# A change to a kernel

A Trainium2 kernel in raw Bass for eight cores. Each change is traced through the code before it is run; then its result is given, and at the end why.

## The inputs

From the reference program:

~~~python
kernel_name = 'mk_macaron_d1_jaxref_r8_61f9f3'
~~~

The reference program's inputs, by name, type and shape, before any split over the cores:

~~~text
L0_attn_hidden_states: float32 [16, 256, 256]
L0_attn_W_in: float32 [256, 1064]
L0_attn_conv_w: float32 [544, 4]
L0_attn_conv_b: float32 [544]
L0_attn_A_log: float32 [8]
L0_attn_D_skip: float32 [8]
L0_attn_dt_bias: float32 [8]
L0_attn_norm_w: float32 [512]
L0_attn_W_out: float32 [512, 256]
L0_ffn_Wg: float32 [2, 256]
L0_ffn_W0a: float32 [512, 256]
L0_ffn_b0a: float32 [512]
L0_ffn_W0b: float32 [256, 512]
L0_ffn_b0b: float32 [256]
L0_ffn_W1a: float32 [512, 256]
L0_ffn_b1a: float32 [512]
L0_ffn_W1b: float32 [256, 512]
L0_ffn_b1b: float32 [256]
~~~

## The kernel

This version passes the check below. Parts that the changes do not touch are left out, as marked.

~~~python
from contextlib import ExitStack
import numpy as np
import concourse.bass as bass
from concourse import mybir
F32 = mybir.dt.float32
BF16 = mybir.dt.bfloat16
F32R = mybir.dt.float32r
ALU = mybir.AluOpType
ACT = mybir.ActivationFunctionType
NCORES = 8
P = 128
BATCH, SEQ, D = 16, 256, 256
NSEQ = BATCH // NCORES
TOKENS = NSEQ * SEQ
TPS = SEQ // P
NTILE = NSEQ * TPS
KD = D // P
FF = 512
NEXP = 2
HT = NEXP * FF // P
NPAIR = HT // 2
DI = 512
NQ = DI // P
NH, HD = 8, 64
NS = 16
TAPS = 4
EPS = 1e-5
TC = TPS * NH
C_ROW, DT_ROW = 32, 64
BC_ROWS = C_ROW + NS
W_BC, W_X, W_G, NWT = 0, 1, 1 + NQ, 1 + 2 * NQ
CONVS = 1 + NQ
Q_B0 = 0
Q_CW = Q_B0 + HT
Q_CB = Q_CW + CONVS * TAPS
Q_DS = Q_CB + CONVS
Q_NW = Q_DS + NQ
Q_DTB = Q_NW + NQ
Q_AL = Q_DTB + NH
Q_END = Q_AL + NH
K_ID = 0
K_TRI = K_ID + 4 * P
K_SUF = K_TRI + P
K_MASK = K_SUF + P
K_FIRST = K_MASK + P
K_END = K_FIRST + 1
A_LOW, A_HIGH = 60.0, 28.7
FAST = 200.0
SPLIT_BY_POOL = (6, 7)
MATRIX_BY_POOL = ((0, 0, 1), (0, 1, 0), (0, 1, 1), (1, 0, 1), (1, 1, 1))
Y_SPLIT_BY_DVE = ((1, 1),)
NORMED_BY_ACT = (3,)
def artanh_series(n):
    nodes = (1 + np.cos(np.pi * (2 * np.arange(n) + 1) / (2 * n))) / 18
    r = np.sqrt(nodes)
    return [float(c) for c in np.linalg.solve(np.vander(nodes, n, increasing=True), 2 * np.arctanh(r) / r)]
NBANK = 8
PSUM_FILLS = [
    [("T", 0), ("L1", 0, 1), ("L1", 0, 2), ("L2", 0, 0, 0), ("L1", 1, 3), ("BC", 0), ("DEC", 0, 0, 1), ("X", 1, 0)],
    [("L1", 0, 0), ("L1", 0, 3), ("L1", 1, 1), ("T", 2), ("DT", 0), ("L2", 1, 1, 1), ("G", 0, 0), ("SB", 1),
     ("SUM", 1), ("O", 0, 1), ("PX", 1, 0), ("HP", 1), ("O", 1, 0), ("L2", 2, 1, 1)],
    [("T", 1), ("L2", 0, 1, 1), ("L2", 1, 0, 0), ("X", 0, 1), ("PX", 0, 1), ("O", 0, 0), ("CPT", 1), ("Y", 1, 0),
     ("L1", 2, 3), ("L2", 2, 1, 0)],
    [("L2", 0, 1, 0), ("L2", 1, 1, 0), ("L2", 1, 0, 1), ("DEC", 0, 1, 1), ("DT", 1), ("X", 1, 1), ("PX", 1, 1),
     ("L1", 2, 0), ("L1", 2, 2), ("O", 1, 1), ("L2", 2, 0, 1), ("L1", 3, 3), ("L2", 3, 1, 1)],
    [("L1", 1, 0), ("L2", 0, 0, 1), ("L1", 1, 2), ("X", 0, 0), ("BC", 1), ("G", 1, 0), ("DEC", 1, 1, 1), ("L1", 2, 1),
     ("Y", 1, 1), ("MS", 1, 0), ("MS", 1, 1), ("L2", 2, 0, 0), ("L1", 3, 2), ("L2", 3, 0, 0)],
    [("SB", 0), ("G", 0, 1), ("CPT", 0), ("Y", 0, 0), ("MS", 0, 0), ("MS", 0, 1)],
    [("SUM", 0), ("DEC", 0, 1, 0), ("DEC", 1, 0, 1), ("DEC", 1, 0, 0), ("T", 4), ("L1", 3, 0), ("L2", 3, 0, 1)],
    [("T", 3), ("DEC", 0, 0, 0), ("PX", 0, 0), ("HP", 0), ("Y", 0, 1), ("G", 1, 1), ("DEC", 1, 1, 0), ("T", 5),
     ("L1", 3, 1), ("L2", 3, 1, 0)],
]
def psum_places():
    return {what: (b, before) for b, fills in enumerate(PSUM_FILLS) for before, what in enumerate(fills)}
WI_PARTS = [slice(KD * P * m, KD * P * n) for m, n in ((W_BC, W_X), (W_X, W_X + 2), (W_X + 2, W_G), (W_G, W_G + 2),
                                                       (W_G + 2, NWT))]
def macaron(nc, x, wa, wb, win, wout, params, consts, wg, bout, out):
    ctx = ExitStack()
    with ctx:
        def sb(name, cols, dt=F32):
            return ctx.enter_context(nc.sbuf_tensor(name, [P, cols], dt))
        def sem(name):
            return ctx.enter_context(nc.semaphore(name))
        X = sb("X", NTILE * D)[:, :].rearrange("p (n d) -> p n d", d=D)
        n_wa, n_wb, n_wi, n_wo = NPAIR * KD * 2 * P, HT * D, NWT * KD * P, NQ * D
        WA = [sb(f"wa_{part}", n_wa, F32R) for part in ("hi", "lo")]
        WB = [sb(f"wb_{part}", n_wb, F32R) for part in ("hi", "lo")]
        WI = [sb(f"wi_{part}", n_wi, F32R) for part in ("hi", "lo")]
        WO = [sb(f"wo_{part}", n_wo, F32R) for part in ("hi", "lo")]
        wa2 = [w[:, :].rearrange("p (m k n) -> p m k n", m=NPAIR, k=KD) for w in WA]
        wb2 = [w[:, :].rearrange("p (k n) -> p k n", k=HT) for w in WB]
        wi2 = [w[:, :].rearrange("p (m k n) -> p m k n", m=NWT, k=KD) for w in WI]
        wo2 = [w[:, :].rearrange("p (k n) -> p k n", k=NQ) for w in WO]
        prm = sb("prm", Q_END)
        cst = sb("cst", K_END)
        ident, ident4 = cst[:, K_ID:K_ID + P], cst[:, K_ID:K_ID + 4 * P]
        bo = sb("bo", NEXP * D)
        wgr = sb("wgr", NEXP * D)
        gprod = [wgr[:, D:2 * D], sb("gprod", D)[:, :]]
        ones = sb("ones", 1)
        stage_ab, stage_io = sb("stage_ab", n_wa + n_wb), sb("stage_io", n_wi + n_wo)
        st_wa, st_wb = stage_ab[:, 0:n_wa], stage_ab[:, n_wa:n_wa + n_wb]
        st_wi, st_wo = stage_io[:, 0:n_wi], stage_io[:, n_wi:n_wi + n_wo]
        def feature_major(place, at):
            return place[:, at:at + NQ * SEQ].rearrange("p (q n) -> p q n", q=NQ)
        n_f = NQ * SEQ
        xs = [feature_major(stage_ab, s * n_f) for s in range(NSEQ)]
        gs = [feature_major(stage_ab, (NSEQ + s) * n_f) for s in range(NSEQ)]
        xd = [feature_major(stage_io, s * n_f) for s in range(NSEQ)]
# ... lines 110 to 112 left out
        NORMS = 3 * NSEQ
# ... lines 114 to 118 left out
        NFF = 2 * NSEQ
# ... lines 120 to 139 left out
        M = [sb(f"M{c}", NH * P) for c in range(TPS)]
# ... lines 141 to 147 left out
        bank = [ctx.enter_context(nc.psum_tensor(f"bank{n}", [P, 512], F32)) for n in range(NBANK)]
# ... lines 149 to 151 left out
        fills_done = [0] * NBANK
        def fill(pe, *what):
            b, before = place[what]
            assert fills_done[b] == before
            fills_done[b] += 1
            if before:
                pe.wait_ge(free[b], before)
            return bank[b], full[b]
        def filling(*what):
            b, _ = place[what]
            return bank[b], full[b]
        def filled(eng, *what):
            b, before = place[what]
            eng.wait_ge(full[b], before + 1)
            return bank[b], free[b]
        def emptied(eng, *what):
            b, before = place[what]
            eng.wait_ge(free[b], before + 1)
        s_x = [sem(f"x_in{n}") for n in range(NTILE)]
        s_wa = [sem(f"wa_in{p}") for p in range(NPAIR)]
        s_wb = [sem(f"wb_in{e}") for e in range(NEXP)]
        s_wi, s_wo, s_prm, s_id, s_cst, s_bo, s_wg, s_out = (sem(n) for n in (
            "wi_in", "wo_in", "params_in", "identity_in", "consts_in", "biases_in", "gate_in", "stored"))
        wa_split, wi_split, wo_split = ([sem(f"{w}_{part}_done") for part in ("hi", "lo")] for w in ("wa", "wi", "wo"))
        wb_hi_done, wb_lo_done = sem("wb_hi_done"), [sem(f"wb_lo{e}_done") for e in range(NEXP)]
        ones_set, bias_set, gate_set, wo_scaled = (sem(n) for n in ("ones_set", "bias_set", "gate_set", "wo_scaled"))
        ln = {e: sem(f"norm_{e}") for e in ("bn", "mv", "veps", "rstd", "shift0", "shift", "xn", "xn_act", "xhi")}
        ff = {e: sem(f"ffn_{e}") for e in ("dot", "masks", "hhi", "hlo", "hlo_pool", "xb0", "xb1", "xb")}
        dt = {e: sem(f"dt_{e}") for e in ("rows", "av", "clip0", "clip1", "eA", "e", "step", "dA")}
        mx = {e: sem(f"mix_{e}") for e in (
            "acc", "tap", "bc", "silu", "xd", "bwcp", "m", "m_pool", "yg", "sq", "yhi", "ssq0", "ylo", "ylo_dve", "ssq", "yr")}
        def product(pe, dst, lhs, rhs, ks, low_rhs=None, begin=True, end=True):
            passes = [(k, a, b) for k in ks for a, b in ((0, 0), (0, 1), (1, 0))]
            if low_rhs:
                passes.sort(key=lambda kab: kab[2])
            for n, (k, a, b) in enumerate(passes):
                if low_rhs and b and not passes[n - 1][2]:
                    low_rhs()
                ins = pe.matmul(dst, lhs(a, k), rhs(b, k), start=begin and n == 0,
                                stop=end and n == len(passes) - 1)
            return ins
        def pool_start(g):
            g.memset(warm, 1.0).then_inc(ones_set, 1)
            g.memset(ones[:, :], 1.0).then_inc(ones_set, 1)
            g.memset(mhalf[:, :], -0.5).then_inc(ones_set, 1)
            g.memset(cpt[:, :], 0.0).then_inc(ones_set, 1)
        def pe_warm(pe, n):
            if n == 0:
                pe.wait_ge(ones_set, 1)
            pe.matmul(bank[NBANK - 1][:, 0:SEQ], warm[:, 0:P], warm, start=True, stop=True)
        def act_warm(a):
            a.wait_ge(ones_set, 2)
            a.activation(ssq[0][:, 0:1], ones[:, :], ACT.Gelu)
        def act_wa_hi(a, p):
            a.wait_ge(s_wa[p], 16)
            cols = slice(p * n_wa // NPAIR, (p + 1) * n_wa // NPAIR)
            a.activation(WA[0][:, cols], st_wa[:, cols], ACT.Copy).then_inc(wa_split[0], 1)
        def dve_wa_lo(v, p):
            v.wait_ge(wa_split[0], p + 1)
            cols = slice(p * n_wa // NPAIR, (p + 1) * n_wa // NPAIR)
            v.tensor_tensor(WA[1][:, cols], st_wa[:, cols], WA[0][:, cols].bitcast(F32),
                            ALU.subtract).then_inc(wa_split[1], 1)
        def act_wb_hi(a, n):
            a.wait_ge(s_wb[n // 2], 16)
            cols = slice(n * n_wb // 4, (n + 1) * n_wb // 4)
            a.activation(WB[0][:, cols], st_wb[:, cols], ACT.Copy).then_inc(wb_hi_done, 1)
        def wb_lo(eng, n):
            eng.wait_ge(wb_hi_done, n + 1)
            cols = slice(n * n_wb // 4, (n + 1) * n_wb // 4)
            eng.tensor_tensor(WB[1][:, cols], st_wb[:, cols], WB[0][:, cols].bitcast(F32),
                              ALU.subtract).then_inc(wb_lo_done[n // 2], 1)
        def act_wi_hi(a, n):
            a.wait_ge(s_wi, 16)
            cols = WI_PARTS[n]
            a.activation(WI[0][:, cols], st_wi[:, cols], ACT.Copy).then_inc(wi_split[0], 1)
        def pool_wi_lo(g, n):
            g.wait_ge(wi_split[0], n + 1)
            cols = WI_PARTS[n]
            g.tensor_tensor(WI[1][:, cols], st_wi[:, cols], WI[0][:, cols].bitcast(F32),
                            ALU.subtract).then_inc(wi_split[1], 1)
        def pool_wo_scale(g):
            g.wait_ge(s_prm, 16)
            g.wait_ge(s_wo, 16)
            w = st_wo.rearrange("p (q d) -> p q d", q=NQ)
            g.tensor_tensor(w, w, prm[:, Q_NW:Q_NW + NQ].unsqueeze(2).broadcast_to([P, NQ, D]), ALU.mult).then_inc(wo_scaled, 1)
        def act_wo_hi(a):
            a.wait_ge(wo_scaled, 1)
            for n in range(2):
                cols = slice(n * n_wo // 2, (n + 1) * n_wo // 2)
                ins = a.activation(WO[0][:, cols], st_wo[:, cols], ACT.Copy)
            ins.then_inc(wo_split[0], 1)
        def pool_wo_lo(g):
            g.wait_ge(wo_split[0], 1)
            g.tensor_tensor(WO[1][:, :], st_wo, WO[0][:, :].bitcast(F32), ALU.subtract).then_inc(wo_split[1], 1)
        def pool_gate(g):
            g.wait_ge(s_wg, 16)
            g.tensor_tensor(wgr[:, 0:D], wgr[:, 0:D], wgr[:, D:2 * D], ALU.subtract).then_inc(gate_set, 1)
        def pool_bias_rows(g):
            g.wait_ge(s_bo, 16)
            g.tensor_tensor(bo[:, 0:D], bo[:, 0:D], bo[:, D:2 * D], ALU.subtract).then_inc(bias_set, 1)
            g.wait_ge(bias_set, 1)
            g.tensor_scalar(bo[:, D:2 * D], bo[:, D:2 * D], 0.5, None, ALU.mult).then_inc(bias_set, 1)
        def dve_stats(v, n, t):
            layer, s = divmod(n, NSEQ)
            if layer == 0:
                v.wait_ge(s_x[s * TPS + t], 16)
            elif layer == 1:
                combined(v, s, t)
            else:
                emptied(v, "O", s, t)
            v.bn_stats(st6[:, n, t, :], X[:, s * TPS + t, :]).then_inc(ln["bn"], 1)
        def dve_moments(v, n):
            v.wait_ge(ln["bn"], (n + 1) * TPS)
            for t in range(TPS):
                ins = v.bn_aggr(mv[:, n, t, :], st6[:, n, t, :])
            ins.then_inc(ln["mv"], 1)
        def dve_veps(v, n):
            v.wait_ge(ln["mv"], n + 1)
            v.tensor_scalar(veps[:, n, :], mv[:, n, :, 1], EPS, None, ALU.add).then_inc(ln["veps"], 1)
        def pool_rstd(g, n):
            if n == 0:
                g.wait_ge(ones_set, 3)
            g.wait_ge(ln["veps"], n + 1)
            g.tensor_tensor(rstd[:, n, :], veps[:, n, :], mhalf[:, :], ALU.pow).then_inc(ln["rstd"], 1)
        def pool_shift(g, n):
            g.wait_ge(ln["rstd"], n + 1)
            g.tensor_tensor(veps[:, n, :], mv[:, n, :, 0], rstd[:, n, :], ALU.mult).then_inc(ln["shift0"], 1)
            g.wait_ge(ln["shift0"], len([m for m in NORMED_BY_ACT if m <= n]))
            g.tensor_scalar(veps[:, n, :], veps[:, n, :], -1.0, None, ALU.mult).then_inc(ln["shift"], 1)
        def act_normed(a, n):
            s = n % NSEQ
            a.wait_ge(ln["shift"], len([m for m in NORMED_BY_ACT if m <= n]))
            for t in range(TPS):
                a.activation(xn[s][:, t, :], X[:, s * TPS + t, :], ACT.Identity, bias=veps[:, n, t:t + 1],
                             scale=rstd[:, n, t:t + 1]).then_inc(ln["xn_act"], 1)
        def normed_there(eng, n, t):
            by_act = len([m for m in NORMED_BY_ACT if m <= n])
            if n in NORMED_BY_ACT:
                eng.wait_ge(ln["xn_act"], (by_act - 1) * TPS + t + 1)
            else:
                eng.wait_ge(ln["xn"], (n - by_act) * TPS + t + 1)
        def dve_normed(v, n):
            s = n % NSEQ
            v.wait_ge(ln["rstd"], n + 1)
            for t in range(TPS):
                v.tensor_scalar(xn[s][:, t, :], X[:, s * TPS + t, :], mv[:, n, t, 0:1], rstd[:, n, t:t + 1],
                                ALU.subtract, ALU.mult).then_inc(ln["xn"], 1)
        def pe_turn(pe, n):
            s = n % NSEQ
            dst, done = fill(pe, "T", n)
            if n == 0:
                pe.wait_ge(s_id, 16)
            for t in range(TPS):
                normed_there(pe, n, t)
                for k in range(KD):
                    ins = pe.transpose(dst[:, k * SEQ + t * P:k * SEQ + (t + 1) * P], xn[s][:, t, k * P:(k + 1) * P],
                                       ident)
            ins.then_inc(done, 1)
        def act_xt_hi(a, n):
            src, _ = filled(a, "T", n)
            a.activation(xt[n % NSEQ][0].rearrange("p k n -> p (k n)"), src[:, :], ACT.Copy).then_inc(ln["xhi"], 1)
        def dve_xt_lo(v, n):
            v.wait_ge(ln["xhi"], n + 1)
            src, done = filled(v, "T", n)
            v.tensor_tensor(xt[n % NSEQ][1].rearrange("p k n -> p (k n)"), src[:, :],
                            xt[n % NSEQ][0].rearrange("p k n -> p (k n)").bitcast(F32),
                            ALU.subtract).then_inc(done, 1)
        def pe_by_xt(pe, n, dst, lhs):
            return product(pe, dst, lhs, lambda a, k: xt[n % NSEQ][a][:, k, :], range(KD),
                           low_rhs=lambda: emptied(pe, "T", n))
        def dve_gate(v, j):
            f, s = divmod(j, NSEQ)
            if j == 0:
                v.wait_ge(gate_set, 1)
            else:
                v.wait_ge(ff["dot"], j)
            normed_there(v, 2 * f * NSEQ + s, TPS - 1)
            for t in range(TPS):
                ins = v.scalar_tensor_tensor(out=gprod[t], in0=xn[s][:, t, :], scalar=1.0, in1=wgr[:, 0:D],
                                             op0=ALU.mult, op1=ALU.mult, accum_out=gdot[:, j, t:t + 1])
            ins.then_inc(ff["dot"], 1)
        def dve_masks(v, j):
            v.wait_ge(ff["dot"], j + 1)
            v.tensor_scalar(m0h[:, j, :], gdot[:, j, :], 0.0, 0.5, ALU.is_ge, ALU.mult)
            v.tensor_scalar(m1h[:, j, :], gdot[:, j, :], 0.0, 0.5, ALU.is_lt, ALU.mult).then_inc(ff["masks"], 1)
        def pe_first(pe, j, p):
            f, s = divmod(j, NSEQ)
            dst, done = fill(pe, "L1", j, p)
            norm = 2 * f * NSEQ + s
            pe.wait_ge(ln["xhi"], norm + 1)
            if j < NSEQ:
                pe.wait_ge(wa_split[1], p + 1)
            for m in range(2):
                ins = pe_by_xt(pe, norm, dst[:, m * SEQ:(m + 1) * SEQ], lambda a, k: wa2[a][:, p, k, m * P:(m + 1) * P])
            ins.then_inc(done, 1)
        def act_hidden(a, j, p):
            n = j * NPAIR + p
            src, done = filled(a, "L1", j, p)
            if j == 0:
                a.wait_ge(s_prm, 16)
            if n >= 2:
                hidden_split(a, n - 2)
            func = ACT.Gelu if p < NPAIR // NEXP else ACT.Relu
            for m in range(2):
                ins = a.activation(hidf[n % 2][:, m, :], src[:, m * SEQ:(m + 1) * SEQ], func,
                                   bias=prm[:, Q_B0 + 2 * p + m:Q_B0 + 2 * p + m + 1])
            ins.then_inc(done, 1)
        def act_hidden_hi(a, j, p):
            n = j * NPAIR + p
            emptied(a, "L1", j, p)
            a.activation(hid[j % NSEQ][0][:, 2 * p:2 * p + 2, :], hidf[n % 2], ACT.Copy).then_inc(ff["hhi"], 1)
        def hidden_lo(eng, j, p):
            n = j * NPAIR + p
            eng.wait_ge(ff["hhi"], n + 1)
            done = ff["hlo_pool"] if n in SPLIT_BY_POOL else ff["hlo"]
            eng.tensor_tensor(hid[j % NSEQ][1][:, 2 * p:2 * p + 2, :], hidf[n % 2],
                              hid[j % NSEQ][0][:, 2 * p:2 * p + 2, :].bitcast(F32), ALU.subtract).then_inc(done, 1)
        def hidden_split(eng, n):
            by_pool = len([m for m in SPLIT_BY_POOL if m <= n])
            if n in SPLIT_BY_POOL:
                eng.wait_ge(ff["hlo_pool"], by_pool)
            else:
                eng.wait_ge(ff["hlo"], n + 1 - by_pool)
        def pe_second(pe, j, t, p):
            s = j % NSEQ
            e, at = divmod(p, NPAIR // NEXP)
            if at == 0:
                dst, done = fill(pe, "L2", j, t, e)
            else:
                dst, done = filling("L2", j, t, e)
            if j < NSEQ:
                pe.wait_ge(wb_lo_done[e], 2)
            hidden_split(pe, j * NPAIR + p)
            ins = product(pe, dst[:, 0:D], lambda a, k: hid[s][a][:, k, t * P:(t + 1) * P],
                          lambda a, k: wb2[a][:, k, :], range(2 * p, 2 * p + 2), begin=(at == 0),
                          end=(at == NPAIR // NEXP - 1))
            if at == NPAIR // NEXP - 1:
                ins.then_inc(done, 1)
        def pool_bias(g, j):
            g.wait_ge(bias_set, 2)
            if j:
                for t in range(TPS):
                    combined(g, j - 1, t)
            for t in range(TPS):
                if j < NSEQ:
                    g.wait_ge(s_x[j * TPS + t], 16)
                else:
                    emptied(g, "O", j - NSEQ, t)
            g.tensor_tensor(xb[:, :, :], X[:, (j % NSEQ) * TPS:(j % NSEQ + 1) * TPS, :],
                            bo[:, D:2 * D].unsqueeze(1).broadcast_to([P, TPS, D]), ALU.add).then_inc(ff["xb1"], 1)
        def pool_bias_chosen(g, j):
            g.wait_ge(bias_set, 2)
            g.wait_ge(ff["masks"], j + 1)
            if j:
                g.wait_ge(ff["xb"], j)
            g.tensor_tensor(bsel[:, :, :], bo[:, 0:D].unsqueeze(1).broadcast_to([P, TPS, D]),
                            m0h[:, j, :].unsqueeze(2).broadcast_to([P, TPS, D]), ALU.mult).then_inc(ff["xb0"], 1)
        def pool_bias_sum(g, j):
            g.wait_ge(ff["xb0"], j + 1)
            g.wait_ge(ff["xb1"], j + 1)
            g.tensor_tensor(xb[:, :, :], xb[:, :, :], bsel[:, :, :], ALU.add).then_inc(ff["xb"], 1)
# ... lines 413 to 419 left out
        def dve_add(v, j, t):
            src, done = filled(v, "L2", j, t, 1)
            emptied(v, "L2", j, t, 0)
            v.scalar_tensor_tensor(out=X[:, (j % NSEQ) * TPS + t, :], in0=src[:, 0:D], scalar=m1h[:, j, t:t + 1],
                                   in1=part[:, t, :], op0=ALU.mult, op1=ALU.add).then_inc(done, 1)
        def combined(eng, j, t):
            emptied(eng, "L2", j, t, NEXP - 1)
        def pe_project(pe, s, dst, tile):
            pe.wait_ge(ln["xhi"], NSEQ + s + 1)
            return pe_by_xt(pe, NSEQ + s, dst, lambda a, k: wi2[a][:, tile, k, :])
        def pe_bcdt(pe, s):
            dst, done = fill(pe, "BC", s)
            pe.wait_ge(wi_split[1], 1)
            pe_project(pe, s, dst[:, 0:SEQ], W_BC).then_inc(done, 1)
        def pe_pair(pe, s, what, pair):
            dst, done = fill(pe, what, s, pair)
            first = (W_X if what == "X" else W_G) + 2 * pair
            pe.wait_ge(wi_split[1], 2 + pair + (2 if what == "G" else 0))
            for m in range(2):
                ins = pe_project(pe, s, dst[:, m * SEQ:(m + 1) * SEQ], first + m)
            ins.then_inc(done, 1)
        def conv_source(n, src):
            if n == 0:
                return slice(0, BC_ROWS), src[0:BC_ROWS, 0:SEQ]
            m = (n - 1) % 2
            return slice(0, P), src[:, m * SEQ:(m + 1) * SEQ]
        def conv_slot(s, n):
            return ("BC", s) if n == 0 else ("X", s, (n - 1) // 2)
        def act_conv(a, s, n):
            src, _ = filled(a, *conv_slot(s, n))
            r, rows = conv_source(n, src)
            w = Q_CW + n * TAPS + TAPS - 1
            a.activation(acc[s][r, n, :], rows, ACT.Identity, bias=prm[r, Q_CB + n:Q_CB + n + 1],
                         scale=prm[r, w:w + 1]).then_inc(mx["acc"], 1)
        def dve_tap(v, s, n, back):
            per_bank = 2 * (TAPS - 1) - 1
# ... lines 456 to 467 left out
        def act_silu_bc(a, s):
            emptied(a, "BC", s)
            if s:
                filled(a, "SB", s - 1)
            a.activation(bt[0:NS, :], acc[s][0:NS, 0, :], ACT.Silu)
            a.activation(ct[0:NS, :], acc[s][C_ROW:C_ROW + NS, 0, :], ACT.Silu).then_inc(mx["bc"], 1)
        def act_silu_x(a, s, pair):
            emptied(a, "X", s, pair)
            a.activation(xs[s][:, 2 * pair:2 * pair + 2, :], acc[s][:, 2 * pair + 1:2 * pair + 3, :],
                         ACT.Silu).then_inc(mx["silu"], 1)
        def act_gate(a, s, pair):
            src, done = filled(a, "G", s, pair)
            a.activation(gs[s][:, 2 * pair:2 * pair + 2, :].rearrange("p q n -> p (q n)"), src[:, :],
                         ACT.Silu).then_inc(done, 1)
        def pool_skip(g, s):
            g.wait_ge(mx["silu"], 2 * s + 2)
            g.tensor_tensor(xd[s][:, :, :], xs[s][:, :, :],
                            prm[:, Q_DS:Q_DS + NQ].unsqueeze(2).broadcast_to([P, NQ, SEQ]), ALU.mult).then_inc(mx["xd"], 1)
        def row(s):
            v, a, u, q = (dtv[s][:, n * TC:(n + 1) * TC] for n in range(4))
            dA, dtt, upto, after = (dec[s][:, k, :, :].rearrange("p c h -> p (c h)") for k in range(4))
            return v, a, u, q, dA, dtt, upto, after
        def by_head(ap):
            return ap.rearrange("p (n h) -> p n h", h=NH)
        def per_head(ap):
            return ap.unsqueeze(1).broadcast_to([P, TPS, NH])
        def act_dt_rows(a, s):
            src, _ = filled(a, "BC", s)
            a.activation(dt_rows[0:NH, :], src[DT_ROW:DT_ROW + NH, 0:SEQ], ACT.Copy).then_inc(dt["rows"], 1)
        def pe_dt(pe, s):
            dst, done = fill(pe, "DT", s)
            pe.wait_ge(dt["rows"], s + 1)
            for c in range(TPS):
                ins = pe.transpose(dst[:, c * NH:(c + 1) * NH], dt_rows[0:NH, c * P:(c + 1) * P], ident[0:NH, 0:NH])
            ins.then_inc(done, 1)
        def dve_dt_raw(v, s):
            r = row(s)[0]
            src, done = filled(v, "DT", s)
            v.tensor_tensor(by_head(r), by_head(src[:, 0:TC]), per_head(prm[:, Q_DTB:Q_DTB + NH]),
                            ALU.add).then_inc(done, 1)
        def dve_dt_abs(v, s):
            r, a = row(s)[0:2]
            emptied(v, "DT", s)
            v.scalar_tensor_tensor(out=a, in0=r, scalar=-1.0, in1=r, op0=ALU.mult, op1=ALU.max).then_inc(dt["av"], 1)
        def dve_clip(v):
            v.wait_ge(s_prm, 16)
            v.tensor_scalar(eA[:, 0:NH], prm[:, Q_AL:Q_AL + NH], A_LOW, None, ALU.min)
            v.tensor_scalar(eA[:, NH:2 * NH], prm[:, Q_AL:Q_AL + NH], A_LOW, 0.0, ALU.subtract,
                            ALU.max).then_inc(dt["clip0"], 1)
            v.wait_ge(dt["clip0"], 1)
            v.tensor_scalar(eA[:, NH:2 * NH], eA[:, NH:2 * NH], A_HIGH, None, ALU.min).then_inc(dt["clip1"], 1)
        def act_clip(a):
            a.wait_ge(dt["clip1"], 1)
            a.activation(eA[:, 2 * NH:4 * NH], eA[:, 0:2 * NH], ACT.Exp).then_inc(dt["eA"], 1)
        def act_e(a, s):
            _, av, _, _, _, _, e, _ = row(s)
            a.wait_ge(dt["av"], s + 1)
            a.activation(e, av, ACT.Exp, scale=-1.0).then_inc(dt["e"], 1)
        SERIES = artanh_series(5)
        DT_STEPS = 8 + len(SERIES)
# ... lines 528 to 559 left out
        def dt_done(eng, s):
            eng.wait_ge(dt["step"], (s + 1) * DT_STEPS)
        def act_dA(a, s):
            av, dA = row(s)[1], row(s)[4]
            dt_done(a, s)
            a.wait_ge(s_cst, 16)
            a.activation(dA, av, ACT.Exp, bias=cst[:, K_FIRST:K_FIRST + 1], scale=-1.0).then_inc(dt["dA"], 1)
        def pe_sums(pe, s):
            a = row(s)[1]
# ... lines 569 to 571 left out
            pe.matmul(dst[:, 0:TC], cst[:, K_TRI:K_TRI + P], a, start=True, stop=True)
            pe.matmul(dst[:, TC:2 * TC], cst[:, K_SUF:K_SUF + P], a, start=True, stop=True).then_inc(done, 1)
        def act_decays(a, s):
            src, done = filled(a, "SUM", s)
            a.activation(dec[s][:, 2:4, :, :].rearrange("p k c h -> p (k c h)"), src[:, 0:2 * TC], ACT.Exp,
                         scale=-1.0).then_inc(done, 1)
        def pe_bc(pe, s):
            dst, done = fill(pe, "SB", s)
            pe.wait_ge(mx["bc"], s + 1)
            for c in range(TPS):
                here = slice(c * P, (c + 1) * P)
                pe.matmul(dst[:, here], bt[0:NS, here], ct[0:NS, here], start=True, stop=True)
            for c, src in enumerate((bt, ct)):
                ins = pe.transpose(dst[:, SEQ + c * NS:SEQ + (c + 1) * NS], src[0:NS, c * P:(c + 1) * P],
                                   ident[0:NS, 0:NS])
            ins.then_inc(done, 1)
        def act_bc(a, s):
            src, done = filled(a, "SB", s)
            a.activation(sbct[s][:, :], src[:, 0:SEQ + TPS * NS], ACT.Copy).then_inc(done, 1)
        def pe_decay(pe, s, c, half):
            dst, done = fill(pe, "DEC", s, c, half)
            pe.wait_ge(dt["dA"], s + 1)
            for h in range(4):
                ins = pe.transpose(dst[:, h * P:(h + 1) * P],
                                   dec[s][:, 0, c, 4 * half + h:4 * half + h + 1].broadcast_to([P, P]), ident)
            ins.then_inc(done, 1)
        def dve_scan(v, s, c, half):
            src, done = filled(v, "DEC", s, c, half)
            if s:
                matrix_there(v, s - 1, c, half)
            v.tensor_tensor_scan(decay[c][half][:, :], src[:, :], ident4, 0.0, ALU.mult, ALU.add).then_inc(done, 1)
        def matrix_there(eng, s, c, half):
            before = [(s2, c2, h) for s2 in range(NSEQ) for c2 in range(TPS) for h in range(2) if (s2, c2, h) <= (s, c, half)]
            by_pool = len([m for m in before if m in MATRIX_BY_POOL])
            if (s, c, half) in MATRIX_BY_POOL:
                eng.wait_ge(mx["m_pool"], by_pool)
            else:
                eng.wait_ge(mx["m"], len(before) - by_pool)
        def matrix(eng, s, c, half):
            emptied(eng, "SB", s)
            emptied(eng, "DEC", s, c, half)
            if s:
                filled(eng, "Y", s - 1, c)
            eng.tensor_tensor(M[c][:, half * 4 * P:(half + 1) * 4 * P].rearrange("p (h t) -> p h t", h=4),
                              decay[c][half][:, :].rearrange("p (h t) -> p h t", h=4),
                              sbct[s][:, c * P:(c + 1) * P].unsqueeze(1).broadcast_to([P, 4, P]),
                              ALU.mult).then_inc(mx["m_pool" if (s, c, half) in MATRIX_BY_POOL else "m"], 1)
        def pe_px(pe, s, c):
            dst, done = fill(pe, "PX", s, c)
            pe.wait_ge(mx["silu"], 2 * s + 2)
            for q in range(NQ):
                ins = pe.transpose(dst[:, q * P:(q + 1) * P], xs[s][:, q, c * P:(c + 1) * P], ident)
            ins.then_inc(done, 1)
        def dve_xdt(v, s, c):
# ... lines 626 to 628 left out
            v.tensor_tensor(xdt[c][:, :].rearrange("p (h d) -> p h d", h=NH),
                            src[:, :].rearrange("p (h d) -> p h d", h=NH),
                            dec[s][:, 1, c, :].unsqueeze(2).broadcast_to([P, NH, HD]), ALU.mult).then_inc(done, 1)
        def pool_scaled_bc(g, s):
            emptied(g, "SB", s)
# ... lines 634 to 642 left out
        def by_pair(q):
            return slice(q * P // NQ, (q + 1) * P // NQ)
        def pe_state(pe, s):
            dst, done = fill(pe, "HP", s)
            pe.wait_ge(mx["bwcp"], s + 1)
            emptied(pe, "PX", s, 0)
            for q in range(NQ):
                ins = pe.matmul(dst[by_pair(q), 0:P], bw[:, by_pair(q)], xdt[0][:, q * P:(q + 1) * P], start=True, stop=True)
            ins.then_inc(done, 1)
        def dve_state(v, s):
            src, done = filled(v, "HP", s)
            if s:
                filled(v, "Y", s - 1, 1)
            v.tensor_tensor(hst[:, :], src[:, 0:P], cst[:, K_MASK:K_MASK + P], ALU.mult).then_inc(done, 1)
        def pe_cpt(pe, s):
            dst, done = fill(pe, "CPT", s)
            pe.wait_ge(mx["bwcp"], s + 1)
            pe.transpose(dst[:, 0:P], cp[:, :], ident).then_inc(done, 1)
        def act_cpt(a, s):
            src, done = filled(a, "CPT", s)
            if s:
                filled(a, "Y", s - 1, 1)
            if s == 0:
                a.wait_ge(ones_set, 4)
            for q in range(NQ):
                ins = a.activation(cpt[by_pair(q), q * P:(q + 1) * P], src[by_pair(q), 0:P], ACT.Copy)
            ins.then_inc(done, 1)
        def pe_y(pe, s, c):
            dst, done = fill(pe, "Y", s, c)
            emptied(pe, "PX", s, c)
            for half in range(2):
                matrix_there(pe, s, c, half)
            if c:
                emptied(pe, "HP", s)
                emptied(pe, "CPT", s)
            if c:
                pe.matmul(dst[:, :], hst[:, :], cpt[:, :], start=True, stop=False, skip_group_check=True)
            for q in range(NQ):
                cols = slice(q * P, (q + 1) * P)
                for h in range(2):
                    ins = pe.matmul(dst[h * HD:(h + 1) * HD, cols], xdt[c][:, (2 * q + h) * HD:(2 * q + h + 1) * HD],
                                    M[c][:, (2 * q + h) * P:(2 * q + h + 1) * P], start=(c == 0), stop=True,
                                    skip_group_check=True)
            ins.then_inc(done, 1)
        def dve_skip(v, s, c):
# ... lines 688 to 693 left out
        def dve_gated(v, s, c):
            y4 = yg[c][:, :].rearrange("p (q t) -> p q t", q=NQ)
            emptied(v, "G", s, 0)
            emptied(v, "G", s, 1)
            emptied(v, "Y", s, c)
            v.tensor_tensor(y4, y4, gs[s][:, :, c * P:(c + 1) * P], ALU.mult).then_inc(mx["yg"], 1)
        def act_y_hi(a, s, c):
            a.wait_ge(mx["yg"], s * TPS + c + 1)
            a.activation(y2[c][0][:, :], yg[c][:, :], ACT.Copy).then_inc(mx["yhi"], 1)
        def act_square(a, s, c):
            a.wait_ge(mx["yg"], s * TPS + c + 1)
            if s == 0:
                a.wait_ge(wo_split[1], 1)
            a.activation(sq[c], yg[c][:, :], ACT.Square).then_inc(mx["sq"], 1)
        def y_lo(eng, s, c):
            eng.wait_ge(mx["yhi"], s * TPS + c + 1)
            eng.tensor_tensor(y2[c][1][:, :], yg[c][:, :], y2[c][0][:, :].bitcast(F32),
                              ALU.subtract).then_inc(mx["ylo_dve" if (s, c) in Y_SPLIT_BY_DVE else "ylo"], 1)
        def y_split(eng, s, c):
            by_dve = len([m for m in Y_SPLIT_BY_DVE if m <= (s, c)])
            if (s, c) in Y_SPLIT_BY_DVE:
                eng.wait_ge(mx["ylo_dve"], by_dve)
            else:
                eng.wait_ge(mx["ylo"], s * TPS + c + 1 - by_dve)
        def pool_squares(g, s, c):
            n = s * TPS + c
            g.wait_ge(mx["sq"], n + 1)
            g.tensor_tensor(sq[c][:, 0:2 * P], sq[c][:, 0:2 * P], sq[c][:, 2 * P:4 * P], ALU.add).then_inc(mx["ssq0"], 1)
            g.wait_ge(mx["ssq0"], n + 1)
            g.tensor_tensor(ssq[c][:, :], sq[c][:, 0:P], sq[c][:, P:2 * P], ALU.add).then_inc(mx["ssq"], 1)
        def pe_ms(pe, s, c):
            dst, done = fill(pe, "MS", s, c)
            pe.wait_ge(ones_set, 3)
            pe.wait_ge(mx["ssq"], s * TPS + c + 1)
            pe.matmul(dst[:, 0:1], ssq[c][:, :], ones[:, :], start=True, stop=True).then_inc(done, 1)
        def pe_out(pe, s, c):
            dst, done = fill(pe, "O", s, c)
            pe.wait_ge(wo_split[1], 1)
            y_split(pe, s, c)
            product(pe, dst[:, 0:D], lambda a, k: y2[c][a][:, k * P:(k + 1) * P], lambda a, k: wo2[a][:, k, :],
                    range(NQ)).then_inc(done, 1)
        def dve_mean_square(v, s, c):
            n = s * TPS + c
            src, done = filled(v, "MS", s, c)
            v.tensor_scalar(yv[:, n:n + 1], src[:, 0:1], 1.0 / DI, EPS, ALU.mult, ALU.add).then_inc(done, 1)
        def pool_rms(g, s, c):
            n = s * TPS + c
            emptied(g, "MS", s, c)
            g.tensor_tensor(yr[:, n:n + 1], yv[:, n:n + 1], mhalf[:, 0:1], ALU.pow).then_inc(mx["yr"], 1)
        def dve_final(v, s, c):
            n = s * TPS + c
            src, done = filled(v, "O", s, c)
            v.wait_ge(mx["yr"], n + 1)
            v.scalar_tensor_tensor(out=X[:, n, :], in0=src[:, 0:D], scalar=yr[:, n:n + 1], in1=X[:, n, :],
                                   op0=ALU.mult, op1=ALU.add).then_inc(done, 1)
        block = ctx.enter_context(nc.Block())
        @block.sync
        def _(sp):
            xv = x.rearrange("(n p) d -> n p d", p=P)
            ov = out.rearrange("(n p) d -> n p d", p=P)
            pair = n_wa // NPAIR
            for t in range(TPS):
                sp.dma_start(X[:, t, :], xv[t]).then_inc(s_x[t], 16)
            sp.dma_start(st_wa[:, 0:pair], wa[:, 0:pair]).then_inc(s_wa[0], 16)
            sp.dma_start(cst[:, 0:P], consts[:, 0:P]).then_inc(s_id, 16)
            sp.dma_start(st_wa[:, pair:2 * pair], wa[:, pair:2 * pair]).then_inc(s_wa[1], 16)
            sp.dma_start(prm[:, :], params).then_inc(s_prm, 16)
            for n in range(TPS, NTILE):
                sp.dma_start(X[:, n, :], xv[n]).then_inc(s_x[n], 16)
            for p in range(2, NPAIR):
                sp.dma_start(st_wa[:, p * pair:(p + 1) * pair], wa[:, p * pair:(p + 1) * pair]).then_inc(s_wa[p], 16)
            sp.dma_start(wgr[:, :], wg).then_inc(s_wg, 16)
            for e in range(NEXP):
                half = slice(e * n_wb // NEXP, (e + 1) * n_wb // NEXP)
                sp.dma_start(st_wb[:, half], wb[:, half]).then_inc(s_wb[e], 16)
            sp.dma_start(bo[:, :], bout).then_inc(s_bo, 16)
            sp.dma_start(st_wi, win).then_inc(s_wi, 16)
            sp.dma_start(cst[:, P:K_END], consts[:, P:K_END]).then_inc(s_cst, 16)
            sp.dma_start(st_wo, wout).then_inc(s_wo, 16)
            for n in range(NTILE):
                combined(sp, NSEQ + n // TPS, n % TPS)
                sp.dma_start(ov[n], X[:, n, :]).then_inc(s_out, 16)
            sp.wait_ge(s_out, 16 * NTILE)
        @block.tensor
        def _(pe):
            for n in range(19):
                pe_warm(pe, n)
            pe_turn(pe, 0)
            for n in range(19, 23):
                pe_warm(pe, n)
            pe_first(pe, 0, 0)
            pe_first(pe, 0, 1)
            pe_first(pe, 0, 3)
            pe_turn(pe, 1)
            pe_first(pe, 0, 2)
            pe_second(pe, 0, 1, 0)
            pe_first(pe, 1, 0)
            pe_second(pe, 0, 1, 1)
            pe_second(pe, 0, 0, 0)
            pe_second(pe, 0, 0, 1)
# ... lines 794 to 871 left out
            pe_second(pe, 3, 0, 0)
            pe_second(pe, 3, 1, 1)
            pe_second(pe, 3, 1, 2)
            pe_second(pe, 3, 0, 2)
            pe_second(pe, 3, 0, 1)
            pe_second(pe, 3, 0, 3)
            pe_second(pe, 3, 1, 3)
        @block.scalar
        def _(a):
            act_warm(a)
            act_wa_hi(a, 0)
            act_wa_hi(a, 1)
            act_xt_hi(a, 0)
            act_wa_hi(a, 2)
            act_wa_hi(a, 3)
            act_hidden(a, 0, 0)
            act_hidden_hi(a, 0, 0)
            act_wb_hi(a, 0)
            act_hidden(a, 0, 1)
            act_wb_hi(a, 1)
            act_hidden_hi(a, 0, 1)
            act_xt_hi(a, 1)
            act_wb_hi(a, 2)
            act_hidden(a, 0, 2)
# ... lines 896 to 965 left out
            act_hidden_hi(a, 2, 3)
            act_xt_hi(a, 5)
            act_hidden(a, 3, 0)
            act_hidden_hi(a, 3, 0)
# ... lines 970 to 973 left out
            act_hidden(a, 3, 3)
            act_hidden_hi(a, 3, 3)
        @block.vector
        def _(v):
            dve_stats(v, 0, 0)
            dve_stats(v, 0, 1)
            dve_moments(v, 0)
            dve_veps(v, 0)
            dve_normed(v, 0)
            dve_wa_lo(v, 0)
            dve_stats(v, 1, 0)
            dve_xt_lo(v, 0)
            dve_wa_lo(v, 1)
            dve_wa_lo(v, 2)
            dve_stats(v, 1, 1)
            dve_wa_lo(v, 3)
            dve_moments(v, 1)
            dve_veps(v, 1)
            dve_gate(v, 0)
            dve_masks(v, 0)
            dve_normed(v, 1)
# ... lines 995 to 997 left out
            hidden_lo(v, 0, 1)
            dve_xt_lo(v, 1)
            hidden_lo(v, 0, 2)
            dve_clip(v)
# ... lines 1002 to 1135 left out
            dve_normed(v, 5)
            dve_xt_lo(v, 5)
            dve_gate(v, 3)
            dve_half(v, 2, 1)
# ... lines 1140 to 1146 left out
            dve_half(v, 3, 1)
            hidden_lo(v, 3, 3)
            dve_half(v, 3, 0)
            dve_add(v, 3, 0)
            dve_add(v, 3, 1)
        @block.gpsimd
        def _(g):
            pool_start(g)
            pool_rstd(g, 0)
            pool_gate(g)
            pool_rstd(g, 1)
            pool_bias_rows(g)
            pool_bias(g, 0)
            pool_bias_chosen(g, 0)
            wb_lo(g, 2)
            wb_lo(g, 3)
            pool_bias_sum(g, 0)
            pool_wo_scale(g)
            pool_wi_lo(g, 0)
            pool_wi_lo(g, 1)
            pool_rstd(g, 2)
            pool_bias(g, 1)
            pool_bias_chosen(g, 1)
            pool_bias_sum(g, 1)
            hidden_lo(g, 1, 2)
            hidden_lo(g, 1, 3)
            pool_wi_lo(g, 2)
            pool_wi_lo(g, 3)
            pool_rstd(g, 3)
            pool_shift(g, 3)
            pool_wi_lo(g, 4)
            pool_scaled_bc(g, 0)
            matrix(g, 0, 0, 1)
            matrix(g, 0, 1, 0)
            pool_skip(g, 0)
            matrix(g, 0, 1, 1)
            pool_wo_lo(g)
            pool_squares(g, 0, 0)
            y_lo(g, 0, 0)
            pool_squares(g, 0, 1)
            y_lo(g, 0, 1)
            pool_rms(g, 0, 0)
            pool_rms(g, 0, 1)
            pool_scaled_bc(g, 1)
            matrix(g, 1, 0, 1)
            pool_rstd(g, 4)
            pool_skip(g, 1)
            pool_bias(g, 2)
            matrix(g, 1, 1, 1)
            y_lo(g, 1, 0)
            pool_squares(g, 1, 0)
            pool_squares(g, 1, 1)
            pool_rms(g, 1, 0)
            pool_bias_chosen(g, 2)
            pool_rms(g, 1, 1)
            pool_rstd(g, 5)
            pool_bias_sum(g, 2)
            pool_bias_chosen(g, 3)
            pool_bias(g, 3)
            pool_bias_sum(g, 3)
def kernel(**inputs):
# ... lines 1208 to 1211 left out
    def tiles(w, k):
        return w.reshape(k, P, -1).transpose(1, 0, 2)
    def flat(w):
        return np.ascontiguousarray(w.reshape(P, -1))
    def rows(v):
        return np.broadcast_to(v.reshape(1, -1), (P, v.size))
    def by_column_tile(w, width):
        return tiles(w, KD).reshape(P, KD, -1, width).transpose(0, 2, 1, 3)
    wa = flat(by_column_tile(np.concatenate([a["ffn_W0a"], a["ffn_W1a"]]).T, 2 * P))
# ... lines 1221 to 1225 left out
    first[:, DT_ROW:DT_ROW + NH] = w[:, 2 * DI + 2 * NS:]
    win = flat(by_column_tile(np.concatenate([first, w[:, DI:2 * DI], w[:, 0:DI]], axis=1), P))
    wout = flat(tiles(a["attn_W_out"], NQ))
    prm = np.zeros((P, Q_END), f)
    prm[:, Q_B0:Q_B0 + HT] = np.concatenate([a["ffn_b0a"], a["ffn_b1a"]]).reshape(HT, P).T
    cw, cb = a["attn_conv_w"], a["attn_conv_b"]
    for n in range(CONVS):
        for at, lo, hi in ([(0, DI, DI + NS), (C_ROW, DI + NS, DI + 2 * NS)] if n == 0 else
                           [(0, (n - 1) * P, n * P)]):
            prm[at:at + hi - lo, Q_CW + n * TAPS:Q_CW + (n + 1) * TAPS] = cw[lo:hi]
            prm[at:at + hi - lo, Q_CB + n] = cb[lo:hi]
    prm[:, Q_DS:Q_DS + NQ] = np.repeat(a["attn_D_skip"], HD).reshape(NQ, P).T
    prm[:, Q_NW:Q_NW + NQ] = a["attn_norm_w"].reshape(NQ, P).T
    prm[:, Q_DTB:Q_DTB + NH] = rows(a["attn_dt_bias"])
    prm[:, Q_AL:Q_AL + NH] = rows(a["attn_A_log"])
    bout = np.ascontiguousarray(np.concatenate([rows(a["ffn_b0b"]), rows(a["ffn_b1b"])], axis=1))
    wg = np.ascontiguousarray(rows(a["ffn_Wg"]))
    cst = np.zeros((P, K_END), f)
    cst[:, K_ID:K_ID + 4 * P] = np.tile(np.eye(P, dtype=f), (1, 4))
    cst[:, K_TRI:K_TRI + P] = np.triu(np.ones((P, P), f))
    cst[:, K_SUF:K_SUF + P] = np.tril(np.ones((P, P), f), -1)
    cst[:, K_MASK:K_MASK + P] = np.tile(np.kron(np.eye(NH // NQ, dtype=f), np.ones((NS, HD), f)), (NQ, 1))
    cst[0, K_FIRST] = -FAST
    x = a["attn_hidden_states"].reshape(NCORES, TOKENS, D)
    shared = {"wa": wa, "wb": wb, "win": win, "wout": wout, "prm": prm, "cst": cst, "wg": wg, "bout": bout}
    nc = bacc.Bacc("TRN2", target_bir_lowering=False, num_devices=NCORES)
    args = [nc.dram_tensor("in_x", (TOKENS, D), F32, kind="ExternalInput").ap()]
    args += [nc.dram_tensor(f"in_{n}", v.shape, F32, kind="ExternalInput").ap() for n, v in shared.items()]
    out = nc.dram_tensor("out_0", (TOKENS, D), F32, kind="ExternalOutput").ap()
    macaron(nc, *args, out)
    each = [dict({f"in_{n}": v for n, v in shared.items()}, in_x=np.ascontiguousarray(x[c])) for c in range(NCORES)]
    r = run_bass_kernel_spmd(nc, each, core_ids=list(range(NCORES)))
    return np.concatenate([r.results[c]["out_0"] for c in range(NCORES)]).reshape(BATCH, SEQ, D)
~~~

## The check

Each version is built for the chip and then run in the instruction-level simulator with its race detector on. The run must end, and the outputs must be finite and agree with the reference within bounds. A version can fail by a data race, a semaphore race, a deadlock, NaN or inf, wrong values, a read of memory that it has not written, or a refusal by the build. The simulator fills memory that was never written with NaN and refuses most reads of bytes that still belong to an earlier tile.

## Change 1, to the kernel above

~~~diff
--- before.py
+++ after.py
@@ -39,7 +39,7 @@
 Q_AL = Q_DTB + NH
 Q_END = Q_AL + NH
 K_ID = 0
-K_TRI = K_ID + 4 * P
+K_TRI = K_ID + P
 K_SUF = K_TRI + P
 K_MASK = K_SUF + P
 K_FIRST = K_MASK + P
@@ -65,7 +65,7 @@
      ("L1", 2, 0), ("L1", 2, 2), ("O", 1, 1), ("L2", 2, 0, 1), ("L1", 3, 3), ("L2", 3, 1, 1)],
     [("L1", 1, 0), ("L2", 0, 0, 1), ("L1", 1, 2), ("X", 0, 0), ("BC", 1), ("G", 1, 0), ("DEC", 1, 1, 1), ("L1", 2, 1),
      ("Y", 1, 1), ("MS", 1, 0), ("MS", 1, 1), ("L2", 2, 0, 0), ("L1", 3, 2), ("L2", 3, 0, 0)],
-    [("SB", 0), ("G", 0, 1), ("CPT", 0), ("Y", 0, 0), ("MS", 0, 0), ("MS", 0, 1)],
+    [("WG",), ("SB", 0), ("G", 0, 1), ("CPT", 0), ("Y", 0, 0), ("MS", 0, 0), ("MS", 0, 1)],
     [("SUM", 0), ("DEC", 0, 1, 0), ("DEC", 1, 0, 1), ("DEC", 1, 0, 0), ("T", 4), ("L1", 3, 0), ("L2", 3, 0, 1)],
     [("T", 3), ("DEC", 0, 0, 0), ("PX", 0, 0), ("HP", 0), ("Y", 0, 1), ("G", 1, 1), ("DEC", 1, 1, 0), ("T", 5),
      ("L1", 3, 1), ("L2", 3, 1, 0)],
@@ -93,11 +93,12 @@
         wo2 = [w[:, :].rearrange("p (k n) -> p k n", k=NQ) for w in WO]
         prm = sb("prm", Q_END)
         cst = sb("cst", K_END)
-        ident, ident4 = cst[:, K_ID:K_ID + P], cst[:, K_ID:K_ID + 4 * P]
+        ident = cst[:, K_ID:K_ID + P]
+        ident4 = sb("ident4", 4 * P)[:, :]
         bo = sb("bo", NEXP * D)
-        wgr = sb("wgr", NEXP * D)
-        gprod = [wgr[:, D:2 * D], sb("gprod", D)[:, :]]
-        ones = sb("ones", 1)
+        wg_row, wgr = sb("gprod", NEXP * D), sb("wgr", D)
+        gprod = [wg_row[:, t * D:(t + 1) * D] for t in range(TPS)]
+        ones, ones_row = sb("ones", 1), sb("ones_row", P)
         stage_ab, stage_io = sb("stage_ab", n_wa + n_wb), sb("stage_io", n_wi + n_wo)
         st_wa, st_wb = stage_ab[:, 0:n_wa], stage_ab[:, n_wa:n_wa + n_wb]
         st_wi, st_wo = stage_io[:, 0:n_wi], stage_io[:, n_wi:n_wi + n_wo]
@@ -174,7 +175,8 @@
             "wi_in", "wo_in", "params_in", "identity_in", "consts_in", "biases_in", "gate_in", "stored"))
         wa_split, wi_split, wo_split = ([sem(f"{w}_{part}_done") for part in ("hi", "lo")] for w in ("wa", "wi", "wo"))
         wb_hi_done, wb_lo_done = sem("wb_hi_done"), [sem(f"wb_lo{e}_done") for e in range(NEXP)]
-        ones_set, bias_set, gate_set, wo_scaled = (sem(n) for n in ("ones_set", "bias_set", "gate_set", "wo_scaled"))
+        ones_set, bias_set, gate_row_set, ident4_set, wo_scaled = (sem(n) for n in (
+            "ones_set", "bias_set", "gate_row_set", "ident4_set", "wo_scaled"))
         ln = {e: sem(f"norm_{e}") for e in ("bn", "mv", "veps", "rstd", "shift0", "shift", "xn", "xn_act", "xhi")}
         ff = {e: sem(f"ffn_{e}") for e in ("dot", "masks", "hhi", "hlo", "hlo_pool", "xb0", "xb1", "xb")}
         dt = {e: sem(f"dt_{e}") for e in ("rows", "av", "clip0", "clip1", "eA", "e", "step", "dA")}
@@ -194,11 +196,16 @@
             g.memset(warm, 1.0).then_inc(ones_set, 1)
             g.memset(ones[:, :], 1.0).then_inc(ones_set, 1)
             g.memset(mhalf[:, :], -0.5).then_inc(ones_set, 1)
+            g.memset(ones_row[0:1, :], 1.0).then_inc(ones_set, 1)
             g.memset(cpt[:, :], 0.0).then_inc(ones_set, 1)
         def pe_warm(pe, n):
             if n == 0:
                 pe.wait_ge(ones_set, 1)
             pe.matmul(bank[NBANK - 1][:, 0:SEQ], warm[:, 0:P], warm, start=True, stop=True)
+        def act_first_loads(a):
+            a.dma_start(cst[:, 0:P], consts[:, 0:P]).then_inc(s_id, 16)
+            a.dma_start(st_wa[:, 0:n_wa // NPAIR], wa[:, 0:n_wa // NPAIR]).then_inc(s_wa[0], 16)
+            a.dma_start(prm[:, :], params).then_inc(s_prm, 16)
         def act_warm(a):
             a.wait_ge(ones_set, 2)
             a.activation(ssq[0][:, 0:1], ones[:, :], ACT.Gelu)
@@ -243,9 +250,21 @@
         def pool_wo_lo(g):
             g.wait_ge(wo_split[0], 1)
             g.tensor_tensor(WO[1][:, :], st_wo, WO[0][:, :].bitcast(F32), ALU.subtract).then_inc(wo_split[1], 1)
-        def pool_gate(g):
-            g.wait_ge(s_wg, 16)
-            g.tensor_tensor(wgr[:, 0:D], wgr[:, 0:D], wgr[:, D:2 * D], ALU.subtract).then_inc(gate_set, 1)
+        def dve_gate_row(v):
+            v.wait_ge(s_wg, 16)
+            v.tensor_tensor(wg_row[0:1, 0:D], wg_row[0:1, 0:D], wg_row[0:1, D:2 * D], ALU.subtract).then_inc(gate_row_set, 1)
+        def pe_gate_rows(pe):
+            dst, done = fill(pe, "WG")
+            pe.wait_ge(ones_set, 4)
+            pe.wait_ge(gate_row_set, 1)
+            pe.matmul(dst[:, 0:D], ones_row[0:1, :], wg_row[0:1, 0:D], start=True, stop=True).then_inc(done, 1)
+        def act_gate_rows(a):
+            src, done = filled(a, "WG")
+            a.activation(wgr[:, :], src[:, 0:D], ACT.Copy).then_inc(done, 1)
+        def pool_ident4(g):
+            g.wait_ge(s_id, 16)
+            g.tensor_copy(ident4.rearrange("p (h n) -> p h n", h=4),
+                          ident.unsqueeze(1).broadcast_to([P, 4, P])).then_inc(ident4_set, 1)
         def pool_bias_rows(g):
             g.wait_ge(s_bo, 16)
             g.tensor_tensor(bo[:, 0:D], bo[:, 0:D], bo[:, D:2 * D], ALU.subtract).then_inc(bias_set, 1)
@@ -322,7 +341,7 @@
         def dve_gate(v, j):
             f, s = divmod(j, NSEQ)
             if j == 0:
-                v.wait_ge(gate_set, 1)
+                emptied(v, "WG")
             else:
                 v.wait_ge(ff["dot"], j)
             normed_there(v, 2 * f * NSEQ + s, TPS - 1)
@@ -597,6 +616,7 @@
             ins.then_inc(done, 1)
         def dve_scan(v, s, c, half):
             src, done = filled(v, "DEC", s, c, half)
+            v.wait_ge(ident4_set, 1)
             if s:
                 matrix_there(v, s - 1, c, half)
             v.tensor_tensor_scan(decay[c][half][:, :], src[:, :], ident4, 0.0, ALU.mult, ALU.add).then_inc(done, 1)
@@ -663,7 +683,7 @@
             if s:
                 filled(a, "Y", s - 1, 1)
             if s == 0:
-                a.wait_ge(ones_set, 4)
+                a.wait_ge(ones_set, 5)
             for q in range(NQ):
                 ins = a.activation(cpt[by_pair(q), q * P:(q + 1) * P], src[by_pair(q), 0:P], ACT.Copy)
             ins.then_inc(done, 1)
@@ -754,15 +774,12 @@
             pair = n_wa // NPAIR
             for t in range(TPS):
                 sp.dma_start(X[:, t, :], xv[t]).then_inc(s_x[t], 16)
-            sp.dma_start(st_wa[:, 0:pair], wa[:, 0:pair]).then_inc(s_wa[0], 16)
-            sp.dma_start(cst[:, 0:P], consts[:, 0:P]).then_inc(s_id, 16)
+            sp.dma_start(wg_row[0:1, :], wg).then_inc(s_wg, 16)
             sp.dma_start(st_wa[:, pair:2 * pair], wa[:, pair:2 * pair]).then_inc(s_wa[1], 16)
-            sp.dma_start(prm[:, :], params).then_inc(s_prm, 16)
             for n in range(TPS, NTILE):
                 sp.dma_start(X[:, n, :], xv[n]).then_inc(s_x[n], 16)
             for p in range(2, NPAIR):
                 sp.dma_start(st_wa[:, p * pair:(p + 1) * pair], wa[:, p * pair:(p + 1) * pair]).then_inc(s_wa[p], 16)
-            sp.dma_start(wgr[:, :], wg).then_inc(s_wg, 16)
             for e in range(NEXP):
                 half = slice(e * n_wb // NEXP, (e + 1) * n_wb // NEXP)
                 sp.dma_start(st_wb[:, half], wb[:, half]).then_inc(s_wb[e], 16)
@@ -776,11 +793,12 @@
             sp.wait_ge(s_out, 16 * NTILE)
         @block.tensor
         def _(pe):
-            for n in range(19):
+            for n in range(34):
                 pe_warm(pe, n)
             pe_turn(pe, 0)
-            for n in range(19, 23):
+            for n in range(34, 40):
                 pe_warm(pe, n)
+            pe_gate_rows(pe)
             pe_first(pe, 0, 0)
             pe_first(pe, 0, 1)
             pe_first(pe, 0, 3)
@@ -878,11 +896,13 @@
             pe_second(pe, 3, 1, 3)
         @block.scalar
         def _(a):
+            act_first_loads(a)
             act_warm(a)
             act_wa_hi(a, 0)
+            act_xt_hi(a, 0)
             act_wa_hi(a, 1)
-            act_xt_hi(a, 0)
             act_wa_hi(a, 2)
+            act_gate_rows(a)
             act_wa_hi(a, 3)
             act_hidden(a, 0, 0)
             act_hidden_hi(a, 0, 0)
@@ -980,9 +1000,10 @@
             dve_moments(v, 0)
             dve_veps(v, 0)
             dve_normed(v, 0)
+            dve_gate_row(v)
             dve_wa_lo(v, 0)
+            dve_xt_lo(v, 0)
             dve_stats(v, 1, 0)
-            dve_xt_lo(v, 0)
             dve_wa_lo(v, 1)
             dve_wa_lo(v, 2)
             dve_stats(v, 1, 1)
@@ -1153,8 +1174,8 @@
         def _(g):
             pool_start(g)
             pool_rstd(g, 0)
-            pool_gate(g)
             pool_rstd(g, 1)
+            pool_ident4(g)
             pool_bias_rows(g)
             pool_bias(g, 0)
             pool_bias_chosen(g, 0)
@@ -1239,9 +1260,9 @@
     prm[:, Q_DTB:Q_DTB + NH] = rows(a["attn_dt_bias"])
     prm[:, Q_AL:Q_AL + NH] = rows(a["attn_A_log"])
     bout = np.ascontiguousarray(np.concatenate([rows(a["ffn_b0b"]), rows(a["ffn_b1b"])], axis=1))
-    wg = np.ascontiguousarray(rows(a["ffn_Wg"]))
+    wg = a["ffn_Wg"].reshape(1, -1)
     cst = np.zeros((P, K_END), f)
-    cst[:, K_ID:K_ID + 4 * P] = np.tile(np.eye(P, dtype=f), (1, 4))
+    cst[:, K_ID:K_ID + P] = np.eye(P, dtype=f)
     cst[:, K_TRI:K_TRI + P] = np.triu(np.ones((P, P), f))
     cst[:, K_SUF:K_SUF + P] = np.tril(np.ones((P, P), f), -1)
     cst[:, K_MASK:K_MASK + P] = np.tile(np.kron(np.eye(NH // NQ, dtype=f), np.ones((NS, HD), f)), (NQ, 1))
~~~

### Trace

1. The hunks, in order.
 - `K_TRI = K_ID + P`: the constants tile shrinks. K_TRI=128, K_SUF=256, K_MASK=384, K_FIRST=512, K_END=513.
 - `PSUM_FILLS[5]` gains `("WG",)` in front.
 - `ident4` becomes its own [128, 512] tile. `wg_row` (named "gprod", 512 columns) holds the raw gate row and the two `gprod` halves. `wgr` is 256 columns. `ones_row` is 128 columns.
 - Semaphores: `gate_set` goes, `gate_row_set` and `ident4_set` come.
 - `pool_start` gains a memset of `ones_row` before `cpt`. `act_first_loads` issues three DMAs.
 - `pool_gate` is replaced by `dve_gate_row`, `pe_gate_rows` and `act_gate_rows`. `pool_ident4` is new.
 - `dve_gate` waits on `emptied(v, "WG")`, `dve_scan` on `ident4_set`, and `act_cpt` on `ones_set` 5.
 - SP loses three loads and moves the gate load. PE warm counts become 34 and 40. ACT, DVE and Pool lists are reordered.
 - The host sends `wg` as (1, 512) and one identity.

2. Constants. The host array is `np.zeros((P, K_END), f)`, with the identity in 0:128, TRI in 128:256, SUF in 256:384, MASK in 384:512 and FIRST in column 512. ACT loads `cst[:, 0:P]` and SP loads `cst[:, P:K_END]`, so 128 + 385 = 513 columns are all written with no overlap. All printed readers use K_ names. `pe_sums` has omitted lines before its matmuls, but the diff does not touch them. Does any slice still reach past 513? `K_FIRST:K_FIRST + 1` is 512:513, the last column.

3. `ident4`. Its writer is `g.tensor_copy(ident4.rearrange(...), ident.unsqueeze(1).broadcast_to([P, 4, P]))` after `g.wait_ge(s_id, 16)`. Both sides are [128, 4, 128] in SBUF, which GpSimd can reach. Four identity blocks result, equal to the former `np.tile`. The reader `dve_scan` first executes `v.wait_ge(ident4_set, 1)`. The first scan used to be ordered after the SP constants load through `act_dA`'s `a.wait_ge(s_cst, 16)`, and that wait remains, so users of MASK keep whatever order it gave them.

4. Bank 5. The new place indices are WG 0, SB 1, G 2, CPT 3, Y 4, MS 5 and MS 6. `fill(pe, "WG")` builds the key `("WG",)`, which is the list entry. `before` is 0, so there is no wait, and `fills_done[5]` becomes 1.
 - `pe_gate_rows` sits right after the 40 warm matmuls, before every layer product and hence before `pe_bc`. The assert for SB therefore sees 1, and PE waits for `free[5] >= 1`.
 - `act_gate_rows` gives that increment after waiting for `full[5] >= 1`.
 - Middle trip: CPT waits for `free[5] >= 3`, given by WG, SB and G. Last trip: the second MS waits for 6.
 - Does the ACT read overlap the next PE write? The wait for `free[5] >= 1` forbids it. Warm matmuls write bank 7, so they do not touch bank 5.

5. The gate matmul: `pe.matmul(dst[:, 0:D], ones_row[0:1, :], wg_row[0:1, 0:D], start=True, stop=True)`. The stationary operand is [1, 128] F32, the moving one is [1, 256] F32, and both start at partition 0. The output is [128, 256] fp32, 1024 bytes of a 2048-byte bank. `start=True` overwrites stale data, as the Trainium skill's PSUM page says of the first matmul of a group. Each output is 1.0 times one value, so the row is copied to all partitions. ACT then copies it to `wgr[:, :]`, 256 columns against 256.

6. Bytes of `ones_row`. The Pool memsets count warm 1, ones 2, mhalf 3, ones_row 4, cpt 5. PE waits for 4 before reading `ones_row`. `act_warm` waits for 2, `pool_rstd` and `pe_ms` for 3, none of them shifted. Only `cpt` moved, and `act_cpt` asks for 5. Pool's queue is in order per core, and completion joins all eight cores. The counts rest on that.

7. Bytes of `wg_row`, the shared tile. SP writes row 0, columns 0:512. DVE waits for `s_wg` 16, then writes 0:256 from 0:256 minus 256:512, elementwise in place. PE waits for `gate_row_set` 1 and reads 0:256. Later `dve_gate(v, 0)` writes all of `gprod[0]` = 0:256 and `gprod[1]` = 256:512. Could that overwrite the row while PE still reads it? `emptied(v, "WG")` waits for `free[5] >= 1`, which follows ACT's read, which follows the matmul's own completion increment. The same chain passes through `gate_row_set`, so the DVE read of 256:512 is also over. The Trainium skill's VectorE page warns that DVE program order alone does not protect a read after write; here a semaphore chain carries it. Partitions 1 to 127 are never read before being written.

8. `wgr` is read first by `dve_gate(v, 0)`, after ACT's write has completed and raised `free[5]`. Calls with j = 1, 2, 3 follow on the same engine, past that wait. The removed `gate_set` had one waiter, replaced here. No printed Pool function needs `s_wg` otherwise.

9. ACT loads. `s_id`, `s_wa[0]` and `s_prm` each get one increment of 16, and SP's versions are deleted, so nothing doubles. Destinations match: `cst[:, 0:P]`, 512 columns of `st_wa`, all of `prm`. A DMA issued from ACT is legal. Readers wait: `act_wa_hi(a, 0)`, `pe_turn` for n = 0, `act_hidden` for j = 0, `dve_clip`, `pool_wo_scale`. ACT also reads `prm` in `act_conv`, well after its own `s_prm` wait. The `wg` DMA is [1, 512] to [1, 512].

10. Cycle search over the reordered start.
 - DVE: stats 0, moments, veps, normed 0 (Pool's rstd), gate row (`s_wg`), wa_lo 0 (ACT's first split), xt_lo 0 (`xhi` 1).
 - ACT: warm, wa_hi 0, xt_hi 0 (PE turn 0), wa_hi 1, wa_hi 2, gate rows (PE), wa_hi 3.
 - PE: turn 0 needs `s_id` and `xn` 2; the gate matmul needs `gate_row_set` 1, given before DVE waits on ACT at all.
 - DVE's wa_lo 3 needs `wa_split[0]` 4, which comes after the gate copy, which comes after the gate matmul; all its producers lie earlier. `dve_gate(v, 0)` comes after that.
 - Does Pool block? `pool_rstd(g, 1)` needs veps 2 from DVE, which never waits on `pool_ident4` before `dve_scan`. No cycle closes.

11. Counts after the swaps. `bn` still reaches 2 before moments 0 and 4 before moments 1, since `dve_xt_lo(v, 0)` does not increment it. `xhi` rises once per norm in the same order. On bank 0, ACT reads T 0 and DVE reads it only after `xhi`, so the two do not meet in the bank.

12. Warm matmuls. `warm` is defined in an omitted line. Raising 19/23 to 34/40 leaves the same position relative to `pe_turn(0)` and `pe_first(0, 0)`, and PE completes matmuls in program order, so each ordering that covered 23 covers 40.

13. Space. The constants tile loses 384 columns, `ident4` adds 512, `ones_row` adds 128, and the gate tiles total 768 before and after. Growth is 256 columns, 1 KiB per partition. The full total cannot be formed from printed lines. The semaphore count grows by one.

14. Weighing. No fault was found. The riskiest new access is the overwrite of `wg_row` by `gprod` in `dve_gate(v, 0)`, closed by `emptied(v, "WG")`. What remains open is the unformed SBUF total, plus omitted lines that might name a changed tile. The forecast is that the version passes.

Verdict before the run: it passes the check (chance of passing: 91 in 100).

### Result

The version passed the check. It also gave the right result on a Trainium2 chip.

## Why change 1 passed

A near version read memory that it had not written, or went out of bounds:

~~~text
RuntimeError: Attempt to read data for sbuf tensor ident4 (id: 17) accessed memory that's uninitialized
~~~

From that version to this one:

~~~diff
--- before.py
+++ after.py
@@ -262,4 +262,8 @@
             src, done = filled(a, "WG")
             a.activation(wgr[:, :], src[:, 0:D], ACT.Copy).then_inc(done, 1)
+        def pool_ident4(g):
+            g.wait_ge(s_id, 16)
+            g.tensor_copy(ident4.rearrange("p (h n) -> p h n", h=4),
+                          ident.unsqueeze(1).broadcast_to([P, 4, P])).then_inc(ident4_set, 1)
         def pool_bias_rows(g):
             g.wait_ge(s_bo, 16)
@@ -613,4 +617,5 @@
         def dve_scan(v, s, c, half):
             src, done = filled(v, "DEC", s, c, half)
+            v.wait_ge(ident4_set, 1)
             if s:
                 matrix_there(v, s - 1, c, half)
@@ -1171,4 +1176,5 @@
             pool_rstd(g, 0)
             pool_rstd(g, 1)
+            pool_ident4(g)
             pool_bias_rows(g)
             pool_bias(g, 0)
~~~

The near version broke at `ident4`. In the old code it was a slice of `cst` that two DMAs filled: columns 0:128 under `s_id`, and columns 128:512 as part of the load under `s_cst`. The first scan was ordered after the second load through `act_dA` and its `a.wait_ge(s_cst, 16)`. The change makes it a separate tile, `sb("ident4", 4 * P)`, which no DMA fills, so that wait no longer covers it.

Two things keep it right. `pool_ident4` waits for `s_id` 16 and writes all four 128-column blocks. `dve_scan` waits for `ident4_set` 1 before it reads them. Pool reaches `pool_ident4(g)` after `pool_rstd(g, 1)`, which depends on nothing that a scan produces, so the wait cannot close a cycle.

The near version has no definition of `pool_ident4`, no call and no wait. Its message names `ident4` as uninitialized. Nothing in that version's printed code writes the tile, and its only printed reader is the `tensor_tensor_scan` in `dve_scan`. The deciding rule, that a read of never-written SBUF is refused, comes from the check's text and the message. What a version with the copy but without the wait would do is not run.

The other reuse, `wg_row` by `gprod`, holds through `emptied(v, "WG")`: the gate matmul and the ACT copy are both finished before `dve_gate(v, 0)` overwrites the row.

The trace in hindsight. The forecast was right. Step 3 decides it: it names the copy, the `s_id` wait, the four blocks and the wait on `ident4_set` 1, the very lines that the near version lacks. The last step ranked the overwrite of `wg_row` as the riskiest access. That is a real risk and correctly closed, but the near version's run shows `ident4` as the one that broke. Step 13 left the SBUF total open and step 14 the omitted lines; the passing result settles both, and the right result on the chip agrees. Step 12 rested on the omitted definition of `warm`, and step 2 on the partly omitted `pe_sums`.

To carry over. When a slice of a DMA-loaded tile becomes a tile of its own, find the instruction that now writes every column of it and the semaphore by which its first reader waits. The old load's wait covers only the old tile.
